# Expert-phase row loading: DMA transpose replaced by a plain prefetching load, TensorE transposes into PSUM and a ScalarE copy, with the TensorE, ScalarE and sync-queue expert loops re-pipelined

A Trainium2 kernel in raw Bass, reviewed for correctness before it was run.

## The reference

~~~python
import numpy as np
import jax
import jax.numpy as jnp
def _softmax(x, axis=-1):
    return jax.nn.softmax(x, axis=axis)
def _gelu(x):
    return jax.nn.gelu(x, approximate=True)
def _silu(x):
    return jax.nn.silu(x)
def _sigmoid(x):
    return jax.nn.sigmoid(x)
def _layernorm(x, axis=-1, eps=1e-05):
    m = jnp.mean(x, axis=axis, keepdims=True)
    v = jnp.var(x, axis=axis, keepdims=True)
    return (x - m) / jnp.sqrt(v + eps)
def _scatter_add(tgt, idx, src, axis=0):
    return tgt.at[idx].add(src)
def _segment_sum(src, seg, n):
    return jax.ops.segment_sum(src, seg, n)
kernel_name = 'mk_adj_ffn_d1_adj_r2_e3c1ee'
def setup_inputs(seed: int=0):
    np.random.seed(seed)
    _w = jnp.asarray
    def _rec_inputs():
        import jax
        import jax.numpy as jnp
        _gk = jax.random.key(seed)
        x = -0.0002928 + 1 * jax.random.normal(jax.random.fold_in(_gk, 1), (16, 512, 128), jnp.float32)
        _w = (1.0 + jnp.arange(512, dtype=jnp.float32)) ** (-0.5)
        _w = _w / _w.mean()
        _pij = jnp.clip(0.00390625 * _w[:, None] * _w[None, :], 0.0, 1.0)
        _a = jax.random.uniform(jax.random.fold_in(_gk, 2), (16, 512, 512)) < _pij
        _af = _a.astype(jnp.float32)
        _af = _af * jax.random.uniform(jax.random.fold_in(_gk, 3), (16, 512, 512), jnp.float32, 0.05, 0.999995)
        adj = _af
        return (x, adj)
    x, adj = _rec_inputs()
    def _L0_gnn_setup():
        import jax, jax.numpy as jnp
        import numpy as np
        B, N, D = (4, 2048, 128)
        DENSITY = 0.02
        key = jax.random.key(seed)
        kx, ka1, ka2, kwt, kbt, kwh, kth = jax.random.split(key, 7)
        x = jax.random.normal(kx, (B, N, D), dtype=jnp.float32)
        mask = jax.random.uniform(ka1, (B, N, N)) < DENSITY
        vals = jax.random.uniform(ka2, (B, N, N), dtype=jnp.float32)
        adj = jnp.where(mask, vals, 0.0).astype(jnp.float32)
        s = 0.02
        W_t = s * jax.random.normal(kwt, (D, D), dtype=jnp.float32)
        b_t = s * jax.random.normal(kbt, (D,), dtype=jnp.float32)
        W_h = s * jax.random.normal(kwh, (D, D), dtype=jnp.float32)
        theta = s * jax.random.normal(kth, (D, D), dtype=jnp.float32)
        return {'x': x, 'adj': adj, 'W_t': W_t, 'b_t': b_t, 'W_h': W_h, 'theta': theta}
    _L0_gnn_all = _L0_gnn_setup()
    _L0_gnn_in = {k: v for k, v in _L0_gnn_all.items() if k in ('W_t', 'b_t', 'W_h', 'theta')}
    del _L0_gnn_all
    def _L0_ffn_setup():
        import jax, jax.numpy as jnp
        import numpy as np
        B, S, D, F, E, K = (8, 1024, 128, 512, 8, 2)
        key = jax.random.key(seed)
        ks = jax.random.split(key, 10)
        s = 0.02
        return {'x': jax.random.normal(ks[0], (B, S, D), dtype=jnp.float32), 'Wr': jax.random.normal(ks[1], (D, E), dtype=jnp.float32) * s, 'W1s': jax.random.normal(ks[2], (D, F), dtype=jnp.float32) * s, 'b1s': jnp.zeros((F,), dtype=jnp.float32), 'W2s': jax.random.normal(ks[3], (F, D), dtype=jnp.float32) * s, 'b2s': jnp.zeros((D,), dtype=jnp.float32), 'W1p': jax.random.normal(ks[4], (E, D, F), dtype=jnp.float32) * s, 'b1p': jnp.zeros((E, F), dtype=jnp.float32), 'W2p': jax.random.normal(ks[5], (E, F, D), dtype=jnp.float32) * s, 'b2p': jnp.zeros((E, D), dtype=jnp.float32)}
    _L0_ffn_all = _L0_ffn_setup()
    _L0_ffn_in = {k: v for k, v in _L0_ffn_all.items() if k in ('Wr', 'W1s', 'b1s', 'W2s', 'b2s', 'W1p', 'b1p', 'W2p', 'b2p')}
    del _L0_ffn_all
    return {'x': x, 'adj': adj, 'L0_gnn_W_t': _L0_gnn_in['W_t'], 'L0_gnn_b_t': _L0_gnn_in['b_t'], 'L0_gnn_W_h': _L0_gnn_in['W_h'], 'L0_gnn_theta': _L0_gnn_in['theta'], 'L0_ffn_Wr': _L0_ffn_in['Wr'], 'L0_ffn_W1s': _L0_ffn_in['W1s'], 'L0_ffn_b1s': _L0_ffn_in['b1s'], 'L0_ffn_W2s': _L0_ffn_in['W2s'], 'L0_ffn_b2s': _L0_ffn_in['b2s'], 'L0_ffn_W1p': _L0_ffn_in['W1p'], 'L0_ffn_b1p': _L0_ffn_in['b1p'], 'L0_ffn_W2p': _L0_ffn_in['W2p'], 'L0_ffn_b2p': _L0_ffn_in['b2p']}
def reference(x, adj, L0_gnn_W_t, L0_gnn_b_t, L0_gnn_W_h, L0_gnn_theta, L0_ffn_Wr, L0_ffn_W1s, L0_ffn_b1s, L0_ffn_W2s, L0_ffn_b2s, L0_ffn_W1p, L0_ffn_b1p, L0_ffn_W2p, L0_ffn_b2p):
    import jax
    import jax.numpy as jnp
    def _L0_gnn_ref(x, adj, W_t, b_t, W_h, theta):
        import jax, jax.numpy as jnp
        import numpy as np
        B, N, D = (4, 2048, 128)
        DENSITY = 0.02
        in_degrees = jnp.sum(adj, axis=-1)
        norm = jnp.power(in_degrees + 1e-06, -0.5)[..., None]
        f_hom = jnp.einsum('bnd,de->bne', x, theta) * norm
        f_hom = jnp.einsum('bnm,bmd->bnd', adj, f_hom) * norm
        f_het = jnp.einsum('bnd,de->bne', x, W_h)
        gate = jax.nn.sigmoid(jnp.einsum('bnd,de->bne', x, W_t) + b_t)
        out = gate * f_hom + (1.0 - gate) * f_het
        return jax.nn.elu(out)
    def _L0_ffn_ref(x, Wr, W1s, b1s, W2s, b2s, W1p, b1p, W2p, b2p):
        import jax, jax.numpy as jnp
        import numpy as np
        B, S, D, F, E, K = (8, 1024, 128, 512, 8, 2)
        gelu = lambda t: jax.nn.gelu(t, approximate=False)
        shared = gelu(x @ W1s + b1s) @ W2s + b2s
        rw = jax.nn.softmax(x @ Wr, axis=-1)
        topw, topi = jax.lax.top_k(rw, K)
        topw = topw / jnp.sum(topw, axis=-1, keepdims=True)
        mask = jnp.sum(jax.nn.one_hot(topi, E, dtype=topw.dtype) * topw[..., None], axis=-2)
        h = gelu(jnp.einsum('bsd,edf->bsef', x, W1p) + b1p)
        priv = jnp.einsum('bsef,efd->bsed', h, W2p) + b2p
        routed = jnp.einsum('bsed,bse->bsd', priv, mask)
        return shared + routed
    x = x + _L0_gnn_ref(_layernorm(x, axis=-1), adj, L0_gnn_W_t, L0_gnn_b_t, L0_gnn_W_h, L0_gnn_theta)
    x = x + _L0_ffn_ref(_layernorm(x, axis=-1), L0_ffn_Wr, L0_ffn_W1s, L0_ffn_b1s, L0_ffn_W2s, L0_ffn_b2s, L0_ffn_W1p, L0_ffn_b1p, L0_ffn_W2p, L0_ffn_b2p)
    return x
_drawn_inputs = setup_inputs
def setup_inputs(seed=0):
    import zlib
    import numpy as np
    out = dict(_drawn_inputs(seed))
    spreads = {'L0_ffn_b1s': (0.0, 0.8),
     'L0_ffn_b2s': (0.0, 0.8),
     'L0_ffn_b1p': (0.0, 0.8),
     'L0_ffn_b2p': (0.0, 2.0)}
    factors = {'L0_gnn_b_t': 5.716,
     'L0_gnn_W_h': 8.0,
     'L0_ffn_Wr': 8.0,
     'L0_ffn_W1s': 8.0,
     'L0_ffn_W2s': 8.0,
     'L0_ffn_W1p': 8.0,
     'L0_ffn_W2p': 8.0}
    for name, (base, spread) in spreads.items():
        noise = np.random.default_rng([zlib.crc32(name.encode()), seed]).standard_normal(out[name].shape)
        drawn = base * np.exp(spread * noise) if base else spread * noise
        out[name] = jnp.asarray(drawn.astype(out[name].dtype))
    for name, factor in factors.items():
        out[name] = (out[name] * factor).astype(out[name].dtype)
    return out
~~~

## The kernel before

This version passed the check below.

Parts that the change does not touch are left out, as marked.

~~~python
from contextlib import ExitStack
import concourse.bass as bass
from concourse import mybir
ALU = mybir.AluOpType
ACT = mybir.ActivationFunctionType
AX = mybir.AxisListType
F32 = mybir.dt.float32
F16 = mybir.dt.float16
I32 = mybir.dt.int32
P = 128
WS = 64.0
BLK = 256
GROUPS = 2
RING = 4
BIG = 1.0e30
LN_EPS, DEG_EPS = 1e-5, 1e-6
MIX_GATE, MIX_HET, MIX_HOM, MIX_X2, MIX = 1, 5, 9, 13, 15
R_M1, R_M2, R_ONE2, R_MASK, R_GAP, R_PREFIX, ROUTE = 1, 7, 11, 12, 13, 15, 22
def build(nc, x, adj, W_t, b_t, W_h, theta, Wr, W1s, b1s, W2s, b2s, W1p, b1p, W2p, b2p, out):
    NB, S, D = x.shape
    T = S // P
    F = W1s.shape[1]
    FC = F // P
    E = Wr.shape[1]
    assert D == P and S == 512 and F == 512 and E == 8 and NB % (2 * GROUPS * RING) == 0
    BG = NB // GROUPS
    GT = BG * S
    REG = GT + BLK
    NBLK = (2 * GT - E) // BLK + E
    NBLK += NBLK % 2
    NK = GROUPS * NBLK
    PADROW = GROUPS * E * REG
    MAXB = GT // BLK
    rows = nc.dram_tensor("expert_rows", (PADROW + BLK, 2 * D), F16, kind="Internal").ap()
    ys = [nc.dram_tensor(f"expert_out{g}", (NBLK * BLK, D), F32, kind="Internal").ap() for g in range(GROUPS)]
    xc_dram = nc.dram_tensor("xn2_t", (NB * P, 2 * S), F16, kind="Internal").ap()
    with ExitStack() as ctx:
        def sb(name, shape, dt=F32):
            return ctx.enter_context(nc.sbuf_tensor(name, shape, dt))
        def sem(name):
            return ctx.enter_context(nc.semaphore(name))
        def sem2(name):
            return [sem(name + "_even"), sem(name + "_odd")]
        ps = ctx.enter_context(nc.psum_tensor("ps", [P, 8, 512], F32))
        ident = sb("ident", [P, P])
        ident16 = sb("ident16", [P, P], F16)
        before = sb("before", [P, P], F16)
        ones16 = sb("ones16", [P, P], F16)
        ones_row = sb("ones_row", [1, P])
        zeros16 = sb("zeros16", [P, 2, 2 * D], F16)
        eps = sb("eps", [P, T, 2])
        mhalf = sb("mhalf", [P, T, 2])
        iota_e = sb("iota_e", [P, T, E])
        blk_iota = sb("blk_iota", [P, NBLK])
        cap_iota = sb("cap_iota", [P, MAXB])
        lower = sb("lower", [P, E, E])
        reg_base = [sb(f"reg_base{g}", [P, E]) for g in range(GROUPS)]
        w_gnn = sb("w_gnn", [P, 3 * D])
        bt_row = sb("bt_row", [1, D])
        wr_f = sb("wr_f", [P, E])
        wr16 = sb("wr16", [P, 2, E], F16)
        w_stage = sb("w_stage", [P, 2, 2, 512])
        w1 = sb("w1", [P, E + 1, 2, F], F16)
        w2 = sb("w2", [P, E + 1, 2, FC, D], F16)
        b1_rows = sb("b1_rows", [P, P])
        b1 = sb("b1", [P, (E + 1) * FC])
# ... lines 67 to 89 left out
        xn2 = sb("xn2", [P, T, D])
        xr = sb("xr", [P, 2, T, 2, D], F16)
        xc = sb("xc", [P, 2, 2, S], F16)
        r_top = sb("r_top", [P, 2, T])
        r_ne = sb("r_ne", [P, T, E])
        r_cand = sb("r_cand", [P, T, E])
        r_idx = sb("r_idx", [P, T])
        r_l2 = sb("r_l2", [P, T, E])
        r_mask = sb("r_mask", [P, 2, T, E], F16)
        r_red = sb("r_red", [P, E])
        prefix = [sb(f"prefix{g}", [P, 2, E], F16) for g in range(GROUPS)]
        r_gap = sb("r_gap", [P, T])
        r_exp = sb("r_exp", [P, T])
# ... lines 103 to 110 left out
        t_cmp = sb("t_cmp", [P, E, MAXB])
        t_nblk = sb("t_nblk", [P, E])
        t_low = sb("t_low", [P, E, E])
        t_start = sb("t_start", [P, E])
        t_end = sb("t_end", [P, E])
        t_delta = sb("t_delta", [P, E])
        t_past = sb("t_past", [P, NBLK, E])
        t_eraw = sb("t_eraw", [P, NBLK])
        t_used = sb("t_used", [P, NBLK])
        t_off = sb("t_off", [P, NBLK])
        t_row = sb("t_row", [P, NBLK])
        tab_e = sb("tab_e", [P, NK], I32)
        tab_row = sb("tab_row", [P, NK], I32)
        tab_pad = sb("tab_pad", [P, GROUPS * E], I32)
        y_prod = sb("y_prod", [P, BG * 2 * T, E])
        y_off = sb("y_off", [P, BG * 2 * T])
        y_idx = sb("y_idx", [P, GROUPS, BG * 2 * T], I32)
        h_sb = adj_sb
        h_hi = sb("h_hi", [P, 2, FC, 512], F16)
        h_lo = sb("h_lo", [P, 2, FC, 512], F16)
        deg_junk = h_hi[:, 0]
        xb = sb("xb", [P, 2, 2, BLK], F16)
        y_sb = sb("y_sb", [P, 2, 2, D])
        xcb = sb("xcb", [P, 2, 2, S], F16)
        yg = sb("yg", [P, RING, 2 * T, D])
        wb = sb("wb", [P, 2, 2 * T])
        acc = sb("acc", [P, 2, T * D])
        const_in, bias_in, w_in = sem("const_in"), sem("bias_in"), sem2("w_in")
        const_made, w_high, w_low, setup_v = sem("const_made"), sem("w_high"), sem("w_low"), sem("setup_v")
        b1_turned, pad_zeroed, empty_zeroed = sem("b1_turned"), sem("pad_zeroed"), sem("empty_zeroed")
        x_in, adj_in = sem2("x_in"), sem2("adj_in")
        x2_saved, xc_saved, keep_saved, scattered = sem2("x2_saved"), sem2("xc_saved"), sem2("keep_saved"), sem2("scattered")
        stats1, eps1, rsq1, xn_done, deg_done = sem("stats1"), sem("eps1"), sem("rsq1"), sem("xn_done"), sem("deg_done")
        adj_turned, adj_out, xn_turned, xn_out = sem("adj_turned"), sem("adj_out"), sem("xn_turned"), sem("xn_out")
        proj_done, th_done, hom_done, mix, elu_exp = sem("proj_done"), sem("th_done"), sem("hom_done"), sem("mix"), sem("elu_exp")
        eps2, rsq2, xn2_done, high_done, low_done = sem("eps2"), sem("rsq2"), sem("xn2_done"), sem("high_done"), sem("low_done")
        xc_turned, xc_out, logits_done, gap_exp, rank_done, route, rows_go = (
            sem("xc_turned"), sem("xc_out"), sem("logits_done"), sem("gap_exp"), sem("rank_done"), sem("route"), sem("rows_go"))
        count_done, tables = sem("count_done"), sem("tables")
        xb_in, y_saved = sem2("xb_in"), sem2("y_saved")
        up_done, h_done, split_hi, split_done, down_done, y_done = (
            sem("up_done"), sem("h_done"), sem("split_hi"), sem("split_done"), sem("down_done"), sem("y_done"))
        xcb_in, out_saved, gathered = sem2("xcb_in"), sem2("out_saved"), [sem(f"gathered{r}") for r in range(RING)]
        sh_up, sh_h, sh_hi, sh_split, sh_down, sh_acc, wb_done = (
            sem("sh_up"), sem("sh_h"), sem("sh_hi"), sem("sh_split"), sem("sh_down"), sem("sh_acc"), sem("wb_done"))
        TABLES = 14
        def back(half, par, n):
            q = (par - n) % 2
            h = half + (par - n - q) // 2
            return 2 * h + q, h, q
        def known(b):
            return isinstance(b, int)
        def steps(eng, body):
            for half in range(2):
                body(half, 0)
            for g in range(GROUPS):
                lo = 2 if g == 0 else g * BG // 2 + 1
                with eng.Fori(lo, (g + 1) * BG // 2 + (g < GROUPS - 1)) as half:
                    body(half, g)
            body(NB // 2, GROUPS - 1)
        block = ctx.enter_context(nc.Block())
        @block.sync
        def _(sp):
            def load(half, par):
                b, turn, p = back(half, par, 0)
                if not (known(b) and b < 2):
                    sp.wait_ge(mix, MIX * (b - 2) + MIX_X2)
                sp.dma_start(xin[:, p], x[bass.ds(b, 1)].rearrange("a (t p) d -> p (a t) d", p=P)).then_inc(x_in[p], 16)
                if not (known(b) and b < 2):
                    sp.wait_ge(adj_turned, T * (b - 1))
                    sp.wait_ge(deg_done, b - 1)
                sp.dma_start(adj_sb[:, p], adj[bass.ds(b, 1)].rearrange("a (t p) m -> p (a t) m", p=P)).then_inc(adj_in[p], 16)
            def save(half, par):
                b, turn, p = back(half, par, 1)
                if not (known(b) and not 0 <= b < NB):
                    sp.wait_ge(mix, MIX * b + MIX_X2)
                    sp.dma_start(x2_all[:, bass.ds(b, 1), :], x2[:, p].rearrange("p t d -> p (t d)")).then_inc(x2_saved[p], 16)
                b, turn, p = back(half, par, 2)
                if not (known(b) and not 0 <= b < NB):
                    sp.wait_ge(xc_out, b + 1)
                    sp.dma_start(xc_dram[bass.ds(b * P, P), :], xc[:, p].rearrange("p h s -> p (h s)")).then_inc(xc_saved[p], 16)
                    sp.wait_ge(route, ROUTE * (b + 1))
                    sp.dma_start(keep[:, bass.ds(b, 1), :], kp[:, p]).then_inc(keep_saved[p], 16)
            def body(half, g):
                for par in range(2):
                    b = back(half, par, 0)[0]
                    if not (known(b) and b >= NB):
                        load(half, par)
                    save(half, par)
            for src, dst in ((W_t, w_gnn[:, 0:D]), (W_h, w_gnn[:, D:2 * D]), (theta, w_gnn[:, 2 * D:3 * D]), (Wr, wr_f[:])):
                sp.dma_start(dst, src).then_inc(const_in, 16)
            sp.dma_start(bt_row[:], b_t.rearrange("(a d) -> a d", a=1)).then_inc(const_in, 16)
            steps(sp, body)
            for g in range(GROUPS):
                sp.wait_ge(tables, TABLES * (g + 1))
                for e in range(E):
                    row = sp.value_load(tab_pad[0:1, g * E + e:g * E + e + 1], min_val=0, max_val=PADROW - BLK)
                    sp.dma_start(rows[bass.ds(row, BLK), :].rearrange("(s p) c -> p s c", p=P), zeros16[:]).then_inc(pad_zeroed, 16)
            sp.wait_ge(pad_zeroed, 16 * GROUPS * E)
            sp.wait_ge(empty_zeroed, 16)
            for q in range(2):
                sp.wait_ge(scattered[q], 16 * 2 * T * NB // 2)
            def rows_in(k, turn, q):
                row = sp.value_load(tab_row[0:1, bass.ds(k, 1)], min_val=0, max_val=PADROW)
                sp.dma_start_transpose(xb[:, q], rows[bass.ds(row, BLK), :]).then_inc(xb_in[q], 16)
            rows_in(0, 0, 0)
            rows_in(1, 0, 1)
            for g in range(GROUPS):
                with sp.Fori(0, NBLK // 2 - (g == GROUPS - 1)) as half:
                    for q in range(2):
                        k = g * NBLK + 2 * half + q
                        sp.wait_ge(y_done, k + 1)
                        sp.dma_start(ys[g][bass.ds((2 * half + q) * BLK, BLK), :].rearrange("(s p) d -> p s d", p=P),
                                     y_sb[:, q]).then_inc(y_saved[q], 16)
                        sp.wait_ge(up_done, 2 * (k + 1))
                        rows_in(k + 2, 0, q)
            for q in range(2):
                k = NK - 2 + q
                sp.wait_ge(y_done, k + 1)
                sp.dma_start(ys[GROUPS - 1][(NBLK - 2 + q) * BLK:(NBLK - 1 + q) * BLK, :].rearrange("(s p) d -> p s d", p=P),
                             y_sb[:, q]).then_inc(y_saved[q], 16)
            def xc_in(b, q):
                sp.dma_start(xcb[:, q].rearrange("p h s -> p (h s)"), xc_dram[bass.ds(b * P, P), :]).then_inc(xcb_in[q], 16)
            def out_to(b, q):
                sp.wait_ge(sh_acc, 9 * (b + 1))
                sp.dma_start(out[bass.ds(b, 1)].rearrange("a (t p) d -> p (a t) d", p=P), acc[:, q].rearrange("p (t d) -> p t d", d=D)
                             ).then_inc(out_saved[q], 16)
            for q in range(2):
                sp.wait_ge(xc_saved[q], 16 * NB // 2)
            xc_in(0, 0)
            xc_in(1, 1)
            with sp.Fori(0, NB // 2 - 1) as half:
                for q in range(2):
                    b = 2 * half + q
                    sp.wait_ge(sh_up, FC * (b + 1))
                    xc_in(b + 2, q)
                    out_to(b, q)
            for q in range(2):
                out_to(NB - 2 + q, q)
            for q in range(2):
                sp.wait_ge(out_saved[q], 16 * NB // 2)
        @block.gpsimd
        def _(pool):
# ... lines 254 to 259 left out
            pool.dma_start(b2s_bc[:], b2s.rearrange("(a d) -> a d", a=1).to_broadcast([P, D])).then_inc(bias_in, 16)
            pool.dma_start(rows[PADROW:PADROW + BLK, :].rearrange("(s p) c -> p s c", p=P), zeros16[:]).then_inc(empty_zeroed, 16)
            pool.memset(ident[:], 0.0).then_inc(const_made, 1)
            pool.memset(before[:], 1.0).then_inc(const_made, 1)
# ... lines 264 to 274 left out
            pool.wait_ge(const_made, 12)
            pool.tensor_copy(ident16[:], ident[:]).then_inc(const_made, 1)
            def weights_in(e, q):
                if e >= 2:
                    pool.wait_ge(w_low, e - 1)
                u, d = (W1p[e], W2p[e]) if e < E else (W1s, W2s)
                pool.dma_start(w_stage[:, q, 0, :], u).then_inc(w_in[q], 16)
                pool.dma_start(w_stage[:, q, 1, :].rearrange("p (c d) -> p c d", c=FC), d.rearrange("(c p) d -> p c d", p=P)).then_inc(w_in[q], 16)
            for e in range(E + 1):
                weights_in(e, e % 2)
            pool.iota(blk_iota[:], [[1, NBLK]], base=0, channel_multiplier=0, allow_small_or_imprecise_dtypes=True).then_inc(const_made, 1)
            pool.iota(cap_iota[:], [[BLK, MAXB]], base=0, channel_multiplier=0, allow_small_or_imprecise_dtypes=True).then_inc(const_made, 1)
            for g in range(GROUPS):
                pool.iota(reg_base[g][:], [[REG, E]], base=g * E * REG, channel_multiplier=0, allow_small_or_imprecise_dtypes=True).then_inc(const_made, 1)
                pool.memset(prefix[g][:], 0.0).then_inc(const_made, 1)
            pool.memset(lower[:], 0.0).then_inc(const_made, 1)
            pool.wait_ge(const_made, 16 + 2 * GROUPS)
            for e in range(1, E):
                pool.memset(lower[:, e, 0:e], 1.0).then_inc(const_made, 1)
# ... lines 294 to 308 left out
            def scatter(half, par):
# ... lines 310 to 314 left out
                for j in range(2 * T):
                    pool.indirect_dma_start(rows, bass.IndirectOffsetOnAxis(ap=idx[:, p, j:j + 1], axis=0),
                                            xr[:, p, j % T].rearrange("p h d -> p (h d)"), None).then_inc(scattered[p], 16)
            def body(half, g):
# ... lines 319 to 326 left out
            steps(pool, body)
            for g in range(GROUPS):
                for q in range(2):
                    pool.wait_ge(y_saved[q], 16 * (g + 1) * NBLK // 2)
                for b in range(g * BG, (g + 1) * BG):
                    r = b % RING
                    if b >= RING:
                        pool.wait_ge(sh_acc, 9 * (b - RING + 1))
                    for j in range(2 * T):
                        n = (b - g * BG) * 2 * T + j
                        pool.indirect_dma_start(yg[:, r, j], None, ys[g],
                                                bass.IndirectOffsetOnAxis(ap=y_idx[:, g, n:n + 1], axis=0)).then_inc(gathered[r], 16)
        @block.scalar
        def _(act):
            def adj_to_sbuf(half, par, j):
                b, turn, p = back(half, par, 1)
                act.wait_ge(adj_turned, T * b + j + 1)
                if j == 0 and not (known(b) and b < 1):
                    act.wait_ge(hom_done, b)
                act.activation(adj_t[:, j], ps[:, j % 2], ACT.Copy).then_inc(adj_out, 1)
            def high(half, par):
                b, turn, p = back(half, par, 2)
                act.wait_ge(xn2_done, b + 1)
                if not (known(b) and b < 2):
                    act.wait_ge(scattered[p], 16 * 2 * T * turn)
                    act.wait_ge(xc_turned, b - 1)
                act.activation(xr[:, p, :, 0, :], xn2[:], ACT.Copy).then_inc(high_done, 1)
            def xn_to_sbuf(half, par):
                b, turn, p = back(half, par, 1)
                act.wait_ge(xn_turned, b + 1)
                if not (known(b) and b < 1):
                    act.wait_ge(proj_done, T * b)
                act.activation(xn_t[:], ps[:, 2], ACT.Copy).then_inc(xn_out, 1)
            def messages(half, par):
                b, turn, p = back(half, par, 1)
# ... lines 362 to 365 left out
                for t in range(T):
                    act.wait_ge(proj_done, T * b + t + 1)
                    act.activation(f_sb[:, t], ps[:, 3 + t % 2, 2 * D:3 * D], ACT.Copy, scale=rs1[:, p, t, 1:2])
                    act.activation(th[:, t], ps[:, 3 + t % 2, 0:D], ACT.Tanh, scale=0.5).then_inc(th_done, 1)
            def degrees(half, par):
# ... lines 371 to 376 left out
                for t in range(T):
                    last = act.activation(deg_junk[:, t], adj_sb[:, p, t], ACT.Copy, accum_out=mvd[:, p, t, 2:3])
                last.then_inc(deg_done, 1)
            def gap(half, par):
# ... lines 381 to 387 left out
            def body(half, g):
                for par in range(2):
# ... lines 390 to 407 left out
                    if known(b) and b == 0:
                        act.wait_ge(b1_turned, 1)
                        act.activation(b1[:], ps[:, 7, 0:(E + 1) * FC], ACT.Copy).then_inc(b1_turned, 1)
                        for e in range(E + 1):
                            act.wait_ge(w_in[e % 2], 32 * (e // 2 + 1))
                            act.activation(w1[:, e, 0, :], w_stage[:, e % 2, 0, :], ACT.Copy, scale=WS)
                            act.activation(w2[:, e, 0].rearrange("p c d -> p (c d)"), w_stage[:, e % 2, 1, :], ACT.Copy, scale=WS).then_inc(w_high, 1)
            steps(act, body)
            act.wait_ge(tables, TABLES * GROUPS)
            act.wait_ge(adj_turned, T * NB)
            def gelu(k, q, first):
                e = act.value_load(tab_e[0:1, bass.ds(k, 1)], min_val=0, max_val=E - 1)
                if not first:
                    act.wait_ge(split_done, k - 1)
                for c in range(FC):
                    if c % 2 == 0:
                        act.wait_ge(up_done, 2 * k + c // 2 + 1)
                    last = act.activation(h_sb[:, q, c, 0:BLK], ps[:, 2 * q + c // 2, (c % 2) * BLK:(c % 2 + 1) * BLK], ACT.Gelu,
                                          bias=b1[:, bass.ds(e * FC + c, 1)], scale=1.0 / WS)
                    if c % 2:
                        last.then_inc(h_done, 1)
            gelu(0, 0, True)
            gelu(1, 1, True)
            with act.Fori(1, NK // 2) as half:
                for q in range(2):
                    gelu(2 * half + q, q, False)
            act.wait_ge(split_done, NK)
            def shared_gelu(b, q, first):
                for c in range(FC):
                    act.wait_ge(sh_up, FC * b + c + 1)
                    if c == 0 and not first:
                        act.wait_ge(sh_split, b - 1)
                    act.activation(h_sb[:, q, c], ps[:, c], ACT.Gelu, bias=b1[:, E * FC + c:E * FC + c + 1],
                                   scale=1.0 / WS).then_inc(sh_h, 1)
            shared_gelu(0, 0, True)
            shared_gelu(1, 1, True)
            with act.Fori(1, NB // 2) as half:
                for q in range(2):
                    shared_gelu(2 * half + q, q, False)
        @block.vector
        def _(dve):
            def normalise(half, par):
                b, turn, p = back(half, par, 1)
                dve.wait_ge(rsq1, b + 1)
                if not (known(b) and b < 1):
                    dve.wait_ge(xn_turned, b)
                for t in range(T):
                    last = dve.tensor_scalar(xn[:, t], xin[:, p, t], mvd[:, p, t, 0:1], rs1[:, p, t, 0:1], ALU.subtract, ALU.mult)
# ... lines 456 to 484 left out
            def xc_to_sbuf(half, par):
                b, turn, p = back(half, par, 2)
                dve.wait_ge(xc_turned, b + 1)
                if not (known(b) and b < 2):
                    dve.wait_ge(xc_saved[p], 16 * turn)
                dve.tensor_copy(xc[:, p].rearrange("p h s -> p (h s)"), ps[:, 6].bitcast(F16)).then_inc(xc_out, 1)
            def gates(half, par):
                b, turn, p = back(half, par, 1)
# ... lines 493 to 588 left out
            def body(half, g):
                for par in range(2):
                    b = back(half, par, 0)[0]
                    s0, s1, s2 = (not (known(b) and not 0 <= b - n < NB) for n in range(3))
                    g3 = (b - 2) // BG if known(b) and s2 else g
                    if s1:
                        normalise(half, par)
# ... lines 596 to 636 left out
            def make_tables(g):
                m = TABLES * g
                own = [g * NBLK, (g + 1) * NBLK]
                dve.wait_ge(count_done, 1)
                dve.tensor_copy(t_cnt[:], ps[:, 7, 128 + g * E:128 + (g + 1) * E]).then_inc(tables, 1)
# ... lines 642 to 652 left out
                dve.tensor_tensor(t_end[:], t_start[:], t_nblk[:], ALU.add).then_inc(tables, 1)
                dve.scalar_tensor_tensor(out=t_delta[:], in0=t_start[:], scalar=float(BLK), in1=reg_base[g][:], op0=ALU.mult, op1=ALU.subtract).then_inc(tables, 1)
                dve.wait_ge(tables, m + 8)
                dve.tensor_tensor(t_past[:], t_end[:].unsqueeze(1).to_broadcast([P, NBLK, E]),
# ... lines 657 to 667 left out
                dve.tensor_tensor(y_idx[:, g].rearrange("p (b k) -> p b k", b=BG), y_off[:].rearrange("p (b k) -> p b k", b=BG),
                                  keep[:, g * BG:(g + 1) * BG, 64:72], ALU.add)
                dve.tensor_tensor(t_past[:], t_eraw[:].unsqueeze(2).to_broadcast([P, NBLK, E]),
                                  iota_e[:, 0, :].unsqueeze(1).to_broadcast([P, NBLK, E]), ALU.is_equal)
                dve.tensor_scalar(t_row[:], blk_iota[:], float(BLK), float(-PADROW), ALU.mult, ALU.add).then_inc(tables, 1)
                dve.wait_ge(tables, m + 11)
                dve.tensor_tensor(t_past[:], t_past[:], t_delta[:].unsqueeze(1).to_broadcast([P, NBLK, E]), ALU.mult)
                dve.tensor_tensor(t_row[:], t_row[:], t_used[:], ALU.mult).then_inc(tables, 1)
                dve.wait_ge(tables, m + 12)
# ... lines 677 to 680 left out
            for q in range(2):
                dve.wait_ge(keep_saved[q], 16 * NB // 2)
            for g in range(GROUPS):
                make_tables(g)
            def split(k, q, first):
                dve.wait_ge(h_done, 2 * (k + 1))
                if not first:
                    dve.wait_ge(down_done, k - 1)
                dve.tensor_copy(h_hi[:, q, :, 0:BLK], h_sb[:, q, :, 0:BLK]).then_inc(split_hi, 1)
                dve.wait_ge(split_hi, k + 1)
                dve.tensor_tensor(h_lo[:, q, :, 0:BLK], h_sb[:, q, :, 0:BLK], h_hi[:, q, :, 0:BLK], ALU.subtract).then_inc(split_done, 1)
            def y_to_sbuf(k, turn, q, first):
                e = dve.value_load(tab_e[0:1, bass.ds(k, 1)], min_val=0, max_val=E - 1)
                dve.wait_ge(down_done, k + 1)
                if not first:
                    dve.wait_ge(y_saved[q], 16 * turn)
                dve.tensor_tensor(y_sb[:, q], ps[:, 4 + q, 0:2 * D].rearrange("p (s d) -> p s d", d=D),
                                  b2[:, bass.ds(e, 1), :].to_broadcast([P, 2, D]), ALU.add).then_inc(y_done, 1)
            split(0, 0, True)
            split(1, 1, True)
# ... lines 701 to 704 left out
            y_to_sbuf(2, 1, 0, False)
            with dve.Fori(2, NK // 2) as half:
                split(2 * half, 0, False)
                y_to_sbuf(2 * half - 1, half - 1, 1, False)
                split(2 * half + 1, 1, False)
                y_to_sbuf(2 * half, half, 0, False)
            y_to_sbuf(NK - 1, NK // 2 - 1, 1, False)
            def shared_split(b, q, first):
                dve.wait_ge(sh_h, FC * (b + 1))
                if not first:
                    dve.wait_ge(sh_down, b - 1)
                dve.tensor_copy(h_hi[:, q], h_sb[:, q]).then_inc(sh_hi, 1)
                dve.wait_ge(sh_hi, b + 1)
                dve.tensor_tensor(h_lo[:, q], h_sb[:, q], h_hi[:, q], ALU.subtract).then_inc(sh_split, 1)
            def add_up(b, turn, r, rturn):
                q = r % 2
                dve.tensor_copy(wb[:, q], keep[:, bass.ds(b, 1), 72:80]).then_inc(wb_done, 1)
                dve.wait_ge(sh_down, b + 1)
                if not (known(b) and b < 2):
                    dve.wait_ge(out_saved[q], 16 * turn)
                dve.scalar_tensor_tensor(out=acc[:, q], in0=ps[:, 4 + q], scalar=1.0 / WS, in1=x2_all[:, bass.ds(b, 1), :],
                                         op0=ALU.mult, op1=ALU.add).then_inc(sh_acc, 1)
                dve.wait_ge(wb_done, b + 1)
# ... lines 728 to 734 left out
            for q in range(2):
                dve.wait_ge(x2_saved[q], 16 * NB // 2)
            dve.wait_ge(down_done, NK)
            shared_split(0, 0, True)
            shared_split(1, 1, True)
# ... lines 740 to 745 left out
            add_up(3, 1, 3, 0)
            with dve.Fori(1, NB // RING - 1) as ring:
                for r in range(RING):
                    b = RING * ring + r
# ... lines 750 to 757 left out
        def _(pe):
# ... lines 759 to 775 left out
            def turn_xc(half, par):
# ... lines 777 to 780 left out
                for h in range(2):
                    for t in range(T):
                        last = pe.transpose(ps[:, 6].bitcast(F16)[:, h * S + t * P:h * S + (t + 1) * P], xr[:, p, t, h], ident16[:])
                last.then_inc(xc_turned, 1)
            def project(half, par):
                b, turn, p = back(half, par, 1)
                pe.wait_ge(xn_out, b + 1)
                for t in range(T):
                    if not (known(b) and b == 0 and t < 2):
                        tb, tt = (b, t - 2) if t >= 2 else (b - 1, t + 2)
                        pe.wait_ge(mix, MIX * tb + tt + 1)
                    lhs = xn_t[:, t * P:(t + 1) * P]
                    pe.matmul(ps[:, 3 + t % 2, 0:3 * D], lhs, w_gnn[:], start=True, stop=False)
                    pe.matmul(ps[:, 3 + t % 2, 0:D], ones_row[:], bt_row[:], start=False, stop=True).then_inc(proj_done, 1)
            def logits(half, par):
                b, turn, p = back(half, par, 2)
                pe.wait_ge(xc_out, b + 1)
                if known(b) and b == 0:
                    pe.wait_ge(setup_v, 3)
                    pe.wait_ge(b1_turned, 2)
                else:
                    pe.wait_ge(route, ROUTE * (b - 1) + 18)
                for t in range(T):
# ... lines 804 to 832 left out
            def body(half, g):
                for par in range(2):
                    b = back(half, par, 0)[0]
                    s0, s1, s2 = (not (known(b) and not 0 <= b - n < NB) for n in range(3))
                    g3 = (b - 2) // BG if known(b) and s2 else g
                    if s1:
                        turn_adj(half, par, 0)
# ... lines 840 to 845 left out
                        turn_adj(half, par, 3)
                        project(half, par)
                    if s2:
                        logits(half, par)
                    if s1:
                        homophily(half, par)
                    if s2:
                        rank(half, par, g3)
            pe.wait_ge(const_made, 13)
            pe.wait_ge(const_in, 16 * 5)
            pe.wait_ge(bias_in, 16 * 4)
            pe.transpose(ps[:, 7, 0:P], b1_rows[:], ident[:]).then_inc(b1_turned, 1)
            steps(pe, body)
            pe.wait_ge(route, ROUTE * NB)
            for g in range(GROUPS):
                last = pe.matmul(ps[:, 7, 128 + g * E:128 + (g + 1) * E], ones16[:], prefix[g][:, 0], start=True, stop=True)
            last.then_inc(count_done, 1)
            pe.wait_ge(tables, TABLES * GROUPS)
            pe.wait_ge(w_low, E + 1)
            def expert(k):
                return pe.value_load(tab_e[0:1, bass.ds(k, 1)], min_val=0, max_val=E - 1)
            def up(e, k, turn, q, first):
                pe.wait_ge(xb_in[q], 16 * (turn + 1))
                if not first:
                    pe.wait_ge(h_done, 2 * (k - 1))
                for c in range(FC):
                    o = ps[:, 2 * q + c // 2, (c % 2) * BLK:(c % 2 + 1) * BLK]
                    hi, lo = (w1[:, bass.ds(e, 1), h, c * P:(c + 1) * P].rearrange("p a f -> p (a f)") for h in range(2))
                    pe.matmul(o, hi, xb[:, q, 0], start=True, stop=False)
                    pe.matmul(o, hi, xb[:, q, 1], start=False, stop=False)
                    last = pe.matmul(o, lo, xb[:, q, 0], start=False, stop=True)
                    if c % 2:
                        last.then_inc(up_done, 1)
            def down(e, k, q, first):
                pe.wait_ge(split_done, k + 1)
                if not first:
                    pe.wait_ge(y_done, k - 1)
                hi, lo = (w2[:, bass.ds(e, 1), h].rearrange("p a c d -> p (a c) d") for h in range(2))
                for s in range(BLK // P):
                    o = ps[:, 4 + q, s * D:(s + 1) * D]
                    for c in range(FC):
                        hh, hl = h_hi[:, q, c, s * P:(s + 1) * P], h_lo[:, q, c, s * P:(s + 1) * P]
                        pe.matmul(o, hh, hi[:, c], start=(c == 0), stop=False)
                        pe.matmul(o, hh, lo[:, c], start=False, stop=False)
                        last = pe.matmul(o, hl, hi[:, c], start=False, stop=(c == FC - 1))
                last.then_inc(down_done, 1)
            e0 = expert(0)
            up(e0, 0, 0, 0, True)
            e1 = expert(1)
            up(e1, 1, 0, 1, True)
            down(e0, 0, 0, True)
            e2 = expert(2)
            up(e2, 2, 1, 0, False)
            down(e1, 1, 1, True)
            with pe.Fori(1, NK // 2 - 1) as half:
                k = 2 * half
                ea = expert(k)
                eb = expert(k + 1)
                up(eb, k + 1, half, 1, False)
                down(ea, k, 0, False)
                ec = expert(k + 2)
                up(ec, k + 2, half + 1, 0, False)
                down(eb, k + 1, 1, False)
            k = NK - 2
            ea, eb = expert(k), expert(k + 1)
            up(eb, k + 1, NK // 2 - 1, 1, False)
            down(ea, k, 0, False)
            down(eb, k + 1, 1, False)
            pe.wait_ge(h_done, 2 * NK)
            pe.wait_ge(y_done, NK)
            def shared_up(b, turn, q, first):
                pe.wait_ge(xcb_in[q], 16 * (turn + 1))
                for c in range(FC):
                    if not first:
                        pe.wait_ge(sh_h, FC * (b - 1) + c + 1)
                    hi, lo = (w1[:, E, h, c * P:(c + 1) * P] for h in range(2))
                    pe.matmul(ps[:, c], hi, xcb[:, q, 0], start=True, stop=False)
                    pe.matmul(ps[:, c], hi, xcb[:, q, 1], start=False, stop=False)
                    pe.matmul(ps[:, c], lo, xcb[:, q, 0], start=False, stop=True).then_inc(sh_up, 1)
            def shared_down(b, q, first):
                pe.wait_ge(sh_split, b + 1)
                if not first:
                    pe.wait_ge(sh_acc, 9 * (b - 2) + 1)
                for t in range(T):
                    o = ps[:, 4 + q, t * D:(t + 1) * D]
                    for c in range(FC):
                        hh, hl = h_hi[:, q, c, t * P:(t + 1) * P], h_lo[:, q, c, t * P:(t + 1) * P]
                        pe.matmul(o, hh, w2[:, E, 0, c], start=(c == 0), stop=False)
                        pe.matmul(o, hh, w2[:, E, 1, c], start=False, stop=False)
# ... lines 935 to 940 left out
            shared_down(1, 1, True)
            with pe.Fori(1, NB // 2 - 1) as half:
                shared_up(2 * half + 1, half, 1, False)
                shared_down(2 * half, 0, False)
# ... lines 945 to 949 left out
_INS = ['x', 'adj', 'L0_gnn_W_t', 'L0_gnn_b_t', 'L0_gnn_W_h', 'L0_gnn_theta', 'L0_ffn_Wr', 'L0_ffn_W1s', 'L0_ffn_b1s',
        'L0_ffn_W2s', 'L0_ffn_b2s', 'L0_ffn_W1p', 'L0_ffn_b1p', 'L0_ffn_W2p', 'L0_ffn_b2p']
_OUTS = [((16, 512, 128), 'float32')]
def kernel(**inputs):
    import numpy as _np
    import concourse.bacc as _bacc
    from concourse import mybir as _mybir
    from concourse.bass_utils import run_bass_kernel_spmd as _run
    nc = _bacc.Bacc("TRN2", target_bir_lowering=False, num_devices=1)
    arrays, args = {}, []
    for name in _INS:
        a = _np.ascontiguousarray(inputs[name])
        arrays[f"in_{name}_dram"] = a
        args.append(nc.dram_tensor(f"in_{name}_dram", a.shape, _mybir.dt.from_np(a.dtype), kind="ExternalInput").ap())
    for i, (shape, dtype) in enumerate(_OUTS):
        dt = _mybir.dt.from_np(_np.dtype(dtype))
        args.append(nc.dram_tensor(f"out_{i}_dram", shape, dt, kind="ExternalOutput").ap())
# ... lines 967 to 971 left out
~~~

## The change

The expert phase used to fetch each 256-row block with a transposing DMA straight into `xb`. This version loads the rows untransposed into a two-slot `rows_sb`, transposes them on TensorE into PSUM banks 6 and 7, and lets ScalarE copy the result to `xb`. The sync queue issues loads six blocks ahead of the stores, and TensorE runs the up projection two blocks ahead of the down projection, so that load, transpose, gelu and split hide behind matmuls.

~~~diff
--- before.py
+++ after.py
@@ -11,8 +11,9 @@
 WS = 64.0
 BLK = 256
 GROUPS = 2
 RING = 4
+AHEAD = 6
 BIG = 1.0e30
 LN_EPS, DEG_EPS = 1e-5, 1e-6
 MIX_GATE, MIX_HET, MIX_HOM, MIX_X2, MIX = 1, 5, 9, 13, 15
 R_M1, R_M2, R_ONE2, R_MASK, R_GAP, R_PREFIX, ROUTE = 1, 7, 11, 12, 13, 15, 22
@@ -128,8 +129,9 @@
         h_sb = adj_sb
         h_hi = sb("h_hi", [P, 2, FC, 512], F16)
         h_lo = sb("h_lo", [P, 2, FC, 512], F16)
         deg_junk = h_hi[:, 0]
+        rows_sb = sb("rows_sb", [P, 2, 2, 2 * D], F16)
         xb = sb("xb", [P, 2, 2, BLK], F16)
         y_sb = sb("y_sb", [P, 2, 2, D])
         xcb = sb("xcb", [P, 2, 2, S], F16)
         yg = sb("yg", [P, RING, 2 * T, D])
@@ -146,9 +148,9 @@
         eps2, rsq2, xn2_done, high_done, low_done = sem("eps2"), sem("rsq2"), sem("xn2_done"), sem("high_done"), sem("low_done")
         xc_turned, xc_out, logits_done, gap_exp, rank_done, route, rows_go = (
             sem("xc_turned"), sem("xc_out"), sem("logits_done"), sem("gap_exp"), sem("rank_done"), sem("route"), sem("rows_go"))
         count_done, tables = sem("count_done"), sem("tables")
-        xb_in, y_saved = sem2("xb_in"), sem2("y_saved")
+        rows_in, y_saved, rows_turned, xb_out = sem2("rows_in"), sem2("y_saved"), sem("rows_turned"), sem("xb_out")
         up_done, h_done, split_hi, split_done, down_done, y_done = (
             sem("up_done"), sem("h_done"), sem("split_hi"), sem("split_done"), sem("down_done"), sem("y_done"))
         xcb_in, out_saved, gathered = sem2("xcb_in"), sem2("out_saved"), [sem(f"gathered{r}") for r in range(RING)]
         sh_up, sh_h, sh_hi, sh_split, sh_down, sh_acc, wb_done = (
@@ -209,27 +211,26 @@
             sp.wait_ge(pad_zeroed, 16 * GROUPS * E)
             sp.wait_ge(empty_zeroed, 16)
             for q in range(2):
                 sp.wait_ge(scattered[q], 16 * 2 * T * NB // 2)
-            def rows_in(k, turn, q):
+            def block_in(k, q, first):
                 row = sp.value_load(tab_row[0:1, bass.ds(k, 1)], min_val=0, max_val=PADROW)
-                sp.dma_start_transpose(xb[:, q], rows[bass.ds(row, BLK), :]).then_inc(xb_in[q], 16)
-            rows_in(0, 0, 0)
-            rows_in(1, 0, 1)
+                if not first:
+                    sp.wait_ge(rows_turned, k - 1)
+                sp.dma_start(rows_sb[:, q], rows[bass.ds(row, BLK), :].rearrange("(s p) c -> p s c", p=P)).then_inc(rows_in[q], 16)
+            def block_out(g, n, q):
+                sp.wait_ge(y_done, g * NBLK + n + 1)
+                sp.dma_start(ys[g][bass.ds(n * BLK, BLK), :].rearrange("(s p) d -> p s d", p=P), y_sb[:, q]).then_inc(y_saved[q], 16)
+            for k in range(AHEAD):
+                block_in(k, k % 2, k < 2)
             for g in range(GROUPS):
-                with sp.Fori(0, NBLK // 2 - (g == GROUPS - 1)) as half:
+                tail = AHEAD if g == GROUPS - 1 else 0
+                with sp.Fori(0, (NBLK - tail) // 2) as half:
                     for q in range(2):
-                        k = g * NBLK + 2 * half + q
-                        sp.wait_ge(y_done, k + 1)
-                        sp.dma_start(ys[g][bass.ds((2 * half + q) * BLK, BLK), :].rearrange("(s p) d -> p s d", p=P),
-                                     y_sb[:, q]).then_inc(y_saved[q], 16)
-                        sp.wait_ge(up_done, 2 * (k + 1))
-                        rows_in(k + 2, 0, q)
-            for q in range(2):
-                k = NK - 2 + q
-                sp.wait_ge(y_done, k + 1)
-                sp.dma_start(ys[GROUPS - 1][(NBLK - 2 + q) * BLK:(NBLK - 1 + q) * BLK, :].rearrange("(s p) d -> p s d", p=P),
-                             y_sb[:, q]).then_inc(y_saved[q], 16)
+                        block_in(g * NBLK + 2 * half + q + AHEAD, q, False)
+                        block_out(g, 2 * half + q, q)
+                for n in range(NBLK - tail, NBLK):
+                    block_out(g, n, n % 2)
             def xc_in(b, q):
                 sp.dma_start(xcb[:, q].rearrange("p h s -> p (h s)"), xc_dram[bass.ds(b * P, P), :]).then_inc(xcb_in[q], 16)
             def out_to(b, q):
                 sp.wait_ge(sh_acc, 9 * (b + 1))
@@ -425,13 +426,24 @@
                     last = act.activation(h_sb[:, q, c, 0:BLK], ps[:, 2 * q + c // 2, (c % 2) * BLK:(c % 2 + 1) * BLK], ACT.Gelu,
                                           bias=b1[:, bass.ds(e * FC + c, 1)], scale=1.0 / WS)
                     if c % 2:
                         last.then_inc(h_done, 1)
-            gelu(0, 0, True)
-            gelu(1, 1, True)
-            with act.Fori(1, NK // 2) as half:
+            def xb_to_sbuf(k, q, first):
+                act.wait_ge(rows_turned, k + 1)
+                if not first:
+                    act.wait_ge(up_done, 2 * (k - 1))
+                act.activation(xb[:, q].rearrange("p h s -> p (h s)"), ps[:, 6 + q].bitcast(F16)[:, 0:2 * BLK], ACT.Copy).then_inc(xb_out, 1)
+            xb_to_sbuf(0, 0, True)
+            xb_to_sbuf(1, 1, True)
+            for k in range(2):
+                gelu(k, k, True)
+                xb_to_sbuf(k + 2, k, False)
+            with act.Fori(1, NK // 2 - 1) as half:
                 for q in range(2):
                     gelu(2 * half + q, q, False)
+                    xb_to_sbuf(2 * half + q + 2, q, False)
+            for q in range(2):
+                gelu(NK - 2 + q, q, False)
             act.wait_ge(split_done, NK)
             def shared_gelu(b, q, first):
                 for c in range(FC):
                     act.wait_ge(sh_up, FC * b + c + 1)
@@ -863,10 +875,19 @@
             pe.wait_ge(tables, TABLES * GROUPS)
             pe.wait_ge(w_low, E + 1)
             def expert(k):
                 return pe.value_load(tab_e[0:1, bass.ds(k, 1)], min_val=0, max_val=E - 1)
-            def up(e, k, turn, q, first):
-                pe.wait_ge(xb_in[q], 16 * (turn + 1))
+            def turn_rows(k, turn, q, first):
+                pe.wait_ge(rows_in[q], 16 * (turn + 1))
+                if not first:
+                    pe.wait_ge(xb_out, k - 1)
+                for h in range(2):
+                    for t in range(BLK // P):
+                        last = pe.transpose(ps[:, 6 + q].bitcast(F16)[:, h * BLK + t * P:h * BLK + (t + 1) * P],
+                                            rows_sb[:, q, t, h * D:(h + 1) * D], ident16[:])
+                last.then_inc(rows_turned, 1)
+            def up(e, k, q, first):
+                pe.wait_ge(xb_out, k + 1)
                 if not first:
                     pe.wait_ge(h_done, 2 * (k - 1))
                 for c in range(FC):
                     o = ps[:, 2 * q + c // 2, (c % 2) * BLK:(c % 2 + 1) * BLK]
@@ -888,30 +909,27 @@
                         pe.matmul(o, hh, hi[:, c], start=(c == 0), stop=False)
                         pe.matmul(o, hh, lo[:, c], start=False, stop=False)
                         last = pe.matmul(o, hl, hi[:, c], start=False, stop=(c == FC - 1))
                 last.then_inc(down_done, 1)
-            e0 = expert(0)
-            up(e0, 0, 0, 0, True)
-            e1 = expert(1)
-            up(e1, 1, 0, 1, True)
-            down(e0, 0, 0, True)
-            e2 = expert(2)
-            up(e2, 2, 1, 0, False)
-            down(e1, 1, 1, True)
-            with pe.Fori(1, NK // 2 - 1) as half:
-                k = 2 * half
-                ea = expert(k)
-                eb = expert(k + 1)
-                up(eb, k + 1, half, 1, False)
-                down(ea, k, 0, False)
-                ec = expert(k + 2)
-                up(ec, k + 2, half + 1, 0, False)
-                down(eb, k + 1, 1, False)
-            k = NK - 2
-            ea, eb = expert(k), expert(k + 1)
-            up(eb, k + 1, NK // 2 - 1, 1, False)
-            down(ea, k, 0, False)
-            down(eb, k + 1, 1, False)
+            turn_rows(0, 0, 0, True)
+            turn_rows(1, 0, 1, True)
+            for k in range(2):
+                up(expert(k), k, k, True)
+                turn_rows(k + 2, 1, k, False)
+            for k in range(2):
+                up(expert(k + 2), k + 2, k, False)
+                turn_rows(k + 4, 2, k, False)
+                down(expert(k), k, k, True)
+            with pe.Fori(1, NK // 2 - 2) as half:
+                for q in range(2):
+                    k = 2 * half + q
+                    up(expert(k + 2), k + 2, q, False)
+                    turn_rows(k + 4, half + 2, q, False)
+                    down(expert(k), k, q, False)
+            for k in range(NK - 4, NK):
+                if k + 2 < NK:
+                    up(expert(k + 2), k + 2, k % 2, False)
+                down(expert(k), k, k % 2, False)
             pe.wait_ge(h_done, 2 * NK)
             pe.wait_ge(y_done, NK)
             def shared_up(b, turn, q, first):
                 pe.wait_ge(xcb_in[q], 16 * (turn + 1))
~~~

## The check

The check is the build for the chip, then a run in the instruction-level simulator with its race detector on. The run must end, and the outputs must be finite and agree with the reference within bounds. The ways it can end:

A. it passes
B. a data race: two accesses to the same memory (SBUF, PSUM or DRAM) that nothing orders, a PSUM bank conflict among them
C. a semaphore race: a wait that different increments can meet, or an increment or clear that is not ordered with a wait and can change what the wait sees
D. deadlock or hang: instructions wait on each other for ever, whether the build finds the cycle, the simulator stops, or the run times out
E. NaN or inf turns up in an output or on the way
F. wrong values: finite, but they differ from the reference by more than the check allows
G. a read of memory that was never written or still holds another tile's data, or an access out of bounds
H. the build refuses the kernel: no space, an operand or instruction that the hardware rules do not allow, or a check of the builder such as low-precision accumulation
I. the chip stops the program with an error

## The review, before the run

Sizes: `NB`=16, `BG`=8, `GT`=4096, so `NBLK` = 31 + 8 = 39, rounded to 40, and `NK` = 80. `NBLK` and `AHEAD` are even, so the parity of a block number is always the `q` used.

**Trip coverage**
- Sync loads: prologue 0..5. Group 0 runs 20 trips and loads 6..45. Group 1 runs (40-6)/2 = 17 trips and loads 46..79.
- Sync stores: group 0 stores 0..39. Group 1 stores 0..33 in the loop and 34..39 in the tail. Each `y_saved[q]` reaches 16·40, and 16·20 after group 0, as gpsimd expects.
- TensorE: turns 0..5, ups 0..3 and downs 0..1 come before the loop. `Fori(1, 38)` gives up 4..77, turn 6..79, down 2..75. The tail gives up 78, 79 and down 76..79.
- ScalarE: copies 0..3 and gelu 0..1, then gelu 2..77 with copies 4..79, then gelu 78 and 79.

**`rows_sb`.** The sync DMA writes it and TensorE reads it. Load k waits `rows_turned >= k - 1`, which means block k-2 is turned. Turn k waits `rows_in[q] >= 16 * (turn + 1)`, with turn 0, 1, 2 and then `half + 2`, which is k//2. Only one load per semaphore is ever in flight, so partial increments cannot mix.

**PSUM banks 6 and 7.** Turn k waits `xb_out >= k - 1`, so ScalarE has emptied block k-2 from that bank. The copy waits `rows_turned >= k + 1`. Earlier users were the `b1_rows` transpose, the xc transposes, logits, ranks and counts. They are closed by `route >= ROUTE * NB` and `tables >= TABLES * GROUPS`, both waited on by TensorE before the first turn. Up uses banks 0..3 and down uses 4 and 5, so there is no overlap.

**`xb`.** Copy k waits `up_done >= 2 * (k - 1)`; up gives two increments per block, so up k-2 is finished. Up k waits `xb_out >= k + 1`.

**Banks 0..3, `h_sb`, `h_hi`, `y_sb`.** Up k still waits `h_done >= 2 * (k - 1)`, down k still waits `split_done` and `y_done`, and the gelu and split waits are unchanged.

**Deadlock.** TensorE's order is up(k+2), turn(k+4), down(k).
- Up(k+2) needs gelu(k) and copy(k+2). ScalarE issues them in that order, and they need up(k) and turn(k+2), both already issued.
- Gelu(k) needs split(k-2), which needs down(k-4), already issued.
- Turn(k+4) needs load k+4, issued just before store k-2. That load follows store k-3, which needs only down(k-3).
- Store n needs down(n), which follows turn(n+4); load n+6 has already been issued.
- VectorE's split(k+1) before y(k) needs up(k+1), which precedes down(k).
- In the prologue, load 5 needs turn 3, which follows up 1 and needs only load 3. No cycle appears.

**Layout.** Row `s*128+p`, column `h*128+d` lands in `rows_sb[p, q, s, h*D+d]`. The transpose puts it at `[d, h*BLK + s*P + p]`, and flat `xb[:, q]` is (h s), which matches `xb[:, q, 0]` as high and `xb[:, q, 1]` as low. Output, input and `ident16` are all fp16, as in `turn_xc`. Each run is 128 even-length contiguous fp16 elements, which the Trainium skill's PSUM page says land at their own addresses. ScalarE only reads fp16 from PSUM, which that page allows.

**Uninitialised reads.** The same DRAM rows are read after the same `scattered`, `pad_zeroed` and `empty_zeroed` waits. All 512 fp16 columns the copy reads are written by the four transposes.

**Numerics.** Transpose and fp16 copy are exact, so the matmul inputs are unchanged.

**Names and resources.** `rows_in` changes from a local function to a semaphore pair, and the function is now `block_in`. Two more semaphores are harmless. PE does four `value_load`s per trip instead of three, with short lives.

**Least trusted: SBUF space.** `rows_sb` adds 2·2·256·2 = 2048 bytes per partition. The visible tensors plus a guess at the hidden ones come to roughly 205 to 212 thousand bytes, against about 208 KiB (212,992) usable per the Trainium skill's SBUF page. It probably fits, but the hidden declarations keep this from being closed.

Chances: A 86%, B 3%, C 1%, D 2%, E 0.5%, F 1.5%, G 1%, H 4.5%, I 0.5%.

Forecast: A.

## The result

The version passed the check.

## Why

The pass agrees with the review's hand trace. Nothing shown is a run with a part left out, so the slips below are worked out from the code and **not run**.

**Slots of `rows_sb` and their counts.** Load k passes `sp.wait_ge(rows_turned, k - 1)` only when turns 0..k-2 have finished, so TensorE has read the slot it overwrites. Turn k-2 itself waited for load k-2 in full through `pe.wait_ge(rows_in[q], 16 * (turn + 1))`. So each semaphore of the pair has one load in flight at a time. Waiting for `k - 2` instead would let load k overwrite the slot while turn k-2 reads it, a data race (not run).

**Banks 6 and 7, and `xb`.** `pe.wait_ge(xb_out, k - 1)` means copy k-2 has left the bank before turn k writes it. `act.wait_ge(rows_turned, k + 1)` holds the copy until all four transposes are done, since the increment sits on the last of them. `act.wait_ge(up_done, 2 * (k - 1))` counts two increments per block, so up k-2 has finished with `xb[:, q]`. Gelu k-2, which stands before copy k on ScalarE, has already waited for the same count, so this wait repeats an order that the queue already gives. Older users of the banks end before TensorE passes `pe.wait_ge(tables, TABLES * GROUPS)`.

**The order of load and store.** TensorE now runs up(k+2), turn(k+4), down(k). Down n therefore stands after turn n+4, and the sync queue must have issued load n+4 before it blocks in store n. It has: with `AHEAD = 6`, load n+6 comes just before store n in the sync loops, and the last six stores follow every load. The wait of load n+6 is for turns up to n+4, which precede down n.

The old sync order, store k and then load k+2, would have closed a cycle here. Load n+4 would stand behind store n, store n would wait for down n, and down n would stand behind turn n+4, which waits for load n+4 (not run).

**The order on ScalarE.** The loop does gelu k and then copy k+2. Up k+2 needs that copy, and gelu k+2 needs up k+2. Placing copy k+2 after gelu k+2 would hang both engines (not run).

**Loop ends.** With `NBLK` = 40 and `NK` = 80, sync loads 0..5, 6..45 and 46..79, and stores 0..39 in each group. TensorE turns 0..79, with the last two in the final trip of `pe.Fori(1, NK // 2 - 2)`. The tail omits turns and guards the ups with `if k + 2 < NK`. Both `AHEAD` and `NBLK` are even, so `q` in the loops equals the parity of the block number. An odd `AHEAD` would load into the wrong slot (not run).

**Layout.** `rows_sb[:, q, t, h * D:(h + 1) * D]` goes to columns `h * BLK + t * P`, and the flat copy keeps (h s). So `xb[:, q, 0]` is still the high half and `xb[:, q, 1]` the low half.

**Not settled.** The pass shows that the extra 2048 bytes per partition fit, but not by what margin. It also does not show whether the new schedule is faster.

## On a chip

The Trainium skill's PSUM page says that a PE transpose of 2-byte elements writes pairs as whole words, and that even, contiguous, aligned runs land at their own addresses. The code's four 128-element fp16 runs meet that condition. No chip run is shown, so the real timing is unknown, and keeping TensorE and ScalarE apart on banks 6 and 7 rests on the semaphore waits in the code.

## The review in hindsight

The forecast was right, and the deadlock trace decided it. The change reorders three queues at once, and the review checked each order against the others: "Turn(k+4) needs load k+4, issued just before store k-2. That load follows store k-3, which needs only down(k-3)." It also counted the trips on sync, TensorE and ScalarE with `NBLK` = 40 and `NK` = 80, which closes off lost or extra increments at the loop ends.

The claim that one load per semaphore is in flight was correct, but stated briefly. It rests on two lines together: the load's wait on `rows_turned`, and the wait on `rows_in[q]` inside the turn that made that count.

The largest doubt was SBUF space. The review worked the added size out exactly and said that the hidden declarations kept the total open. That was the right amount of doubt, and the build settled it. No real flaw shows in the reasoning.

## What to carry to other kernels

When a consumer engine is made to run further ahead, check every in-order queue that mixes loads and stores: the load the consumer needs must stand before any store that waits for that consumer's later work. Write each queue's order with block numbers and follow one steady trip, then the prologue and the tail. For a two-slot buffer on DMA semaphores, check that the wait before a load proves that the previous load on that semaphore was already consumed. The Trainium skill's DMA page warns that two transfers in flight on one semaphore can satisfy a wait early.
